# Shorter kernel tail using a ScalarE square root, with reordered Pool quad sums and earlier VectorE z cuts

A Trainium2 kernel in raw Bass, reviewed for correctness before it was run.

## The reference

~~~python
import numpy as np
import jax
import jax.numpy as jnp
def _softmax(x, axis=-1):
    return jax.nn.softmax(x, axis=axis)
def _gelu(x):
    return jax.nn.gelu(x, approximate=True)
def _silu(x):
    return jax.nn.silu(x)
def _sigmoid(x):
    return jax.nn.sigmoid(x)
def _layernorm(x, axis=-1, eps=1e-05):
    m = jnp.mean(x, axis=axis, keepdims=True)
    v = jnp.var(x, axis=axis, keepdims=True)
    return (x - m) / jnp.sqrt(v + eps)
def _scatter_add(tgt, idx, src, axis=0):
    return tgt.at[idx].add(src)
def _segment_sum(src, seg, n):
    return jax.ops.segment_sum(src, seg, n)
kernel_name = 'mk_seq_postln_d1_jaxref_r8_44db34'
def setup_inputs(seed: int=0):
    np.random.seed(seed)
    _w = jnp.asarray
    def _L0_attn_setup():
        import jax, jax.numpy as jnp
        import numpy as np
        B, T, H, S, F, G = (2, 256, 512, 128, 1248, 6)
        GRAD_ORDER_MIN = 4
        THD = 2.5
        key = jax.random.key(seed)
        ks = jax.random.split(key, 9)
        sc = 0.02
        hidden_states = jax.random.normal(ks[0], (B, T, H), jnp.float32)
        up_w = jax.random.normal(ks[1], (S, H), jnp.float32) * sc
        gate_w = jax.random.normal(ks[2], (S, H), jnp.float32) / np.sqrt(H)
        local_point = jax.random.normal(ks[3], (S,), jnp.float32)
        local_approx_output = jax.random.normal(ks[4], (H, S), jnp.float32) * sc
        fuse_weight = jax.random.normal(ks[5], (H, S, G), jnp.float32) * sc
        discount_factor = jnp.asarray(np.cumsum(np.log(np.arange(1, G + 1, dtype=np.float64))), jnp.float32)
        ffn_gate_w = jax.random.normal(ks[6], (F, H), jnp.float32) * sc
        ffn_up_w = jax.random.normal(ks[7], (F, H), jnp.float32) * sc
        ffn_down_w = jax.random.normal(ks[8], (H, F), jnp.float32) * sc
        return {'hidden_states': hidden_states, 'up_w': up_w, 'gate_w': gate_w, 'local_point': local_point, 'local_approx_output': local_approx_output, 'fuse_weight': fuse_weight, 'discount_factor': discount_factor, 'ffn_gate_w': ffn_gate_w, 'ffn_up_w': ffn_up_w, 'ffn_down_w': ffn_down_w}
    _L0_attn_in = _L0_attn_setup()
    def _L0_ffn_setup():
        import jax, jax.numpy as jnp
        import numpy as np
        DIM = 512
        INTER = 1792
        SPARSITY = 32
        RANK = 16
        key = jax.random.key(seed)
        ks = jax.random.split(key, 5)
        B, T = (32, 1)
        x = jax.random.normal(ks[0], (B, T, DIM), dtype=jnp.float32)
        c1_w = jax.random.normal(ks[1], (RANK, DIM), dtype=jnp.float32) * (1.0 / np.sqrt(DIM))
        c2_w = jax.random.normal(ks[2], (INTER, RANK), dtype=jnp.float32) * (1.0 / np.sqrt(RANK))
        w1 = jax.random.normal(ks[3], (INTER, DIM), dtype=jnp.float32) * (1.0 / np.sqrt(DIM))
        w2t = jax.random.normal(ks[4], (INTER, DIM), dtype=jnp.float32) * (1.0 / np.sqrt(INTER))
        return {'x': x, 'c1_w': c1_w, 'c2_w': c2_w, 'w1': w1, 'w2t': w2t}
    _L0_ffn_in = _L0_ffn_setup()
    _d = {'L0_attn_hidden_states': _L0_attn_in['hidden_states'], 'L0_attn_up_w': _L0_attn_in['up_w'], 'L0_attn_gate_w': _L0_attn_in['gate_w'], 'L0_attn_local_point': _L0_attn_in['local_point'], 'L0_attn_local_approx_output': _L0_attn_in['local_approx_output'], 'L0_attn_fuse_weight': _L0_attn_in['fuse_weight'], 'L0_attn_discount_factor': _L0_attn_in['discount_factor'], 'L0_attn_ffn_gate_w': _L0_attn_in['ffn_gate_w'], 'L0_attn_ffn_up_w': _L0_attn_in['ffn_up_w'], 'L0_attn_ffn_down_w': _L0_attn_in['ffn_down_w'], 'L0_ffn_c1_w': _L0_ffn_in['c1_w'], 'L0_ffn_c2_w': _L0_ffn_in['c2_w'], 'L0_ffn_w1': _L0_ffn_in['w1'], 'L0_ffn_w2t': _L0_ffn_in['w2t']}
    _x0 = _d['L0_attn_hidden_states']
    _d['L0_attn_hidden_states'] = jax.random.normal(jax.random.fold_in(jax.random.key(seed), 1), (2, 1024, 512), dtype=_x0.dtype)
    del _x0
    return _d
def reference(L0_attn_hidden_states, L0_attn_up_w, L0_attn_gate_w, L0_attn_local_point, L0_attn_local_approx_output, L0_attn_fuse_weight, L0_attn_discount_factor, L0_attn_ffn_gate_w, L0_attn_ffn_up_w, L0_attn_ffn_down_w, L0_ffn_c1_w, L0_ffn_c2_w, L0_ffn_w1, L0_ffn_w2t):
    def _L0_attn_ref(hidden_states, up_w, gate_w, local_point, local_approx_output, fuse_weight, discount_factor, ffn_gate_w, ffn_up_w, ffn_down_w):
        import jax, jax.numpy as jnp
        import numpy as np
        B, T, H, S, F, G = (2, 256, 512, 128, 1248, 6)
        GRAD_ORDER_MIN = 4
        THD = 2.5
        approx_up = hidden_states @ up_w.T
        gate_pre = hidden_states @ gate_w.T
        delta = gate_pre - local_point
        neg_factor = jnp.where(delta > 0, 1.0, -1.0).astype(hidden_states.dtype)
        delta_abs = jnp.abs(delta)
        log_delta = jnp.log(delta_abs)
        keep = (delta_abs <= THD).astype(hidden_states.dtype)
        approx_out = approx_up @ local_approx_output.T
        for idx in range(G):
            m = idx + 1
            dterm = jnp.exp(log_delta * m - discount_factor[idx])
            if m % 2 == 1:
                dterm = dterm * neg_factor
            tmp = dterm * approx_up
            if m > GRAD_ORDER_MIN:
                tmp = tmp * keep
            approx_out = approx_out + tmp @ fuse_weight[:, :, idx].T
        ffn_out = jax.nn.silu(hidden_states @ ffn_gate_w.T) * (hidden_states @ ffn_up_w.T) @ ffn_down_w.T
        return approx_out + ffn_out
    def _L0_ffn_ref(x, c1_w, c2_w, w1, w2t):
        import jax, jax.numpy as jnp
        import numpy as np
        DIM = 512
        INTER = 1792
        SPARSITY = 32
        RANK = 16
        B, T, M = x.shape
        xf = x.reshape(B * T, M)
        inter = xf @ c1_w.T @ c2_w.T
        n_blocks = INTER // SPARSITY
        blk = inter.reshape(B * T, n_blocks, SPARSITY)
        idx = jnp.argmax(blk, axis=-1) + jnp.arange(0, INTER, SPARSITY)
        w1_g = w1[idx]
        w2_g = w2t[idx]
        h = jax.nn.relu(jnp.einsum('bkm,bm->bk', w1_g, xf))
        out = jnp.einsum('bk,bkm->bm', h, w2_g)
        return out.reshape(B, T, M)
    x = L0_attn_hidden_states
    x = _layernorm(x + _L0_attn_ref(x, L0_attn_up_w, L0_attn_gate_w, L0_attn_local_point, L0_attn_local_approx_output, L0_attn_fuse_weight, L0_attn_discount_factor, L0_attn_ffn_gate_w, L0_attn_ffn_up_w, L0_attn_ffn_down_w), axis=-1)
    x = _layernorm(x + _L0_ffn_ref(x, L0_ffn_c1_w, L0_ffn_c2_w, L0_ffn_w1, L0_ffn_w2t), axis=-1)
    return x
_drawn_inputs = setup_inputs
def setup_inputs(seed=0):
    import zlib
    import numpy as np
    out = dict(_drawn_inputs(seed))
    spreads = {}
    factors = {}
    for name, (base, spread) in spreads.items():
        noise = np.random.default_rng([zlib.crc32(name.encode()), seed]).standard_normal(out[name].shape)
        drawn = base * np.exp(spread * noise) if base else spread * noise
        out[name] = jnp.asarray(drawn.astype(out[name].dtype))
    for name, factor in factors.items():
        out[name] = (out[name] * factor).astype(out[name].dtype)
    return out
~~~

## The kernel before

This version passed the check below.

Parts that the change does not touch are left out, as marked.

~~~python
from contextlib import ExitStack
import concourse.bass as bass
from concourse import mybir
F32 = mybir.dt.float32
F16 = mybir.dt.float16
BF16 = mybir.dt.bfloat16
I32 = mybir.dt.int32
U8 = mybir.dt.uint8
ALU = mybir.AluOpType
ACT = mybir.ActivationFunctionType
AX = mybir.AxisListType
P = 128
TOKENS, H, S, G = 2048, 512, 128, 6
F1, F2, RANK, SPARSITY = 1248, 1792, 16, 32
THD, EPS = 2.5, 1e-5
KC = H // P
GT = 512
GROUPS = TOKENS // GT
TPG = GT // P
C1 = -(-F1 // P)
C2 = F2 // P
U1, U2 = C1 // 2, C2 // 2
LATE = U2 - 2
BLOCKS = F2 // SPARSITY
COPIES = P // RANK
PICK_COLS = 448
PICKS = F2 // PICK_COLS
PB = PICK_COLS // SPARSITY
BPC = P // SPARSITY
# ... lines 30 to 32 left out
AUX_AT = W2_AT + C2 * W2_SLOT
AUX_WORDS = 2048
W1_AT = AUX_AT + AUX_WORDS
BIG_WORDS = W1_AT + C1 * W1_SLOT
TERMS = G + 1
RING = 3
XT_AT = W2_AT
FUSE_AT = XT_AT + 2 * KC * GT
UG_AT = FUSE_AT + (TERMS + 1) * H
TERM_AT = UG_AT + KC * 2 * S
THIRD_XT_AT = TERM_AT + TERMS * GT
assert THIRD_XT_AT + KC * GT <= W1_AT - W1_SLOT
TOP = 13
X1_SCALE = 2.0 ** 9
TOP2 = 12
HID_SCALE = 2.0 ** -17
CONST_COLS = 5 + SPARSITY + P
PEAK_PARTS = (2, 3, 6, 9, 10, 11, 12)
PEAK_X1, PEAK_W1, PEAK_W2 = 2, GROUPS + 1, GROUPS + 2
X_ORDER = (0, 3, 1, 2)
SPREAD_TILES = GROUPS * TPG
HT = GT // 2
KH = KC // 2
BLK = KH * P
QUAD = 4 * BLK
SLOT_S3, SLOT_S2, SLOT_S4, SLOT_S1 = range(4)
SLOT_T1, SLOT_T3, SLOT_T4, SLOT_T2 = range(4)
SPREAD_HALVES = ((0, 8), (8, C2))
SUM_JOBS = (("w", 0), ("w", 1), ("w", 2), ("x", 0, 0), ("x", 0, 1), ("w", 3), ("w", 4), ("w", 5), ("w", 6),
            ("x", 1, 0), ("x", 1, 1), ("x", 2, 0), ("x", 2, 1), ("x", 3, 0), ("x", 3, 1))
JOB_IN_SWIGLU = {9: 0, 12: 1, 14: 2, 17: 3, 18: 4, 19: 5}
JOB_IN_SPARSE = {0: 6, 2: 7, 3: 8, 4: 9, 5: 10, 10: 11, 12: 12, 17: 13, 19: 14}
Z_AT = {0: 11, 4: 12, 7: 13, 11: 14, 14: 15}
PICKS_AT = {2: (11, 0), 3: (11, 2), 5: (12, 0), 6: (12, 2), 9: (13, 0), 10: (13, 2), 12: (14, 0), 13: (14, 2), 16: (15, 0), 17: (15, 2)}
# ... lines 67 to 75 left out
def program(nc, x, x_t, ug_t, point, discount, fuse_t, w1_all, c1_t, c2_rep, w2_all, consts, out):
    ctx = ExitStack()
    with ctx:
        def sb(name, shape, dt):
            return ctx.enter_context(nc.sbuf_tensor(name, shape, dt))
        def sem(name):
            return ctx.enter_context(nc.semaphore(name))
# ... lines 83 to 171 left out
        TRIO = 3 * BLK
        SPREAD_AT = (W1_AT + 6 * W1_SLOT, W1_AT + 4 * W1_SLOT)
        X_SUMS_AT = (W1_AT + 8 * W1_SLOT, W1_AT + 2 * W1_SLOT)
        W_SUMS_AT = {3: W1_AT + 8 * W1_SLOT + 2 * QUAD, 4: W1_AT + 6 * W1_SLOT + 2 * QUAD, 5: W1_AT + 4 * W1_SLOT + 2 * TRIO,
# ... lines 176 to 198 left out
        spread_rows = nc.dram_tensor("spread_rows", [BLOCKS, SPREAD_TILES * P], F16).ap()
        def bank(name):
            return ctx.enter_context(nc.psum_tensor(name, [P, 512], F32))
# ... lines 202 to 204 left out
        HALF = H // 2
# ... lines 206 to 237 left out
        fuse_lo = sem("fuse_lo")
        vstep = sem("vstep")
        delta_ready, terms_ready, banks_added = sem("delta_ready"), sem("terms_ready"), sem("banks_added")
        term_scaled, fuse_scaled, c2_rest = sem("term_scaled"), sem("fuse_scaled"), sem("c2_rest")
        max_part, x_scaled, w_scaled, xlo_ready = sem("max_part"), sem("x_scaled"), sem("w_scaled"), sem("xlo_ready")
        w1_lo, w2_lo, swiglu_ready = sem("w1_lo"), sem("w2_lo"), sem("swiglu_ready")
        x1_ready, x1_lo, score_used = sem("x1_ready"), sem("x1_lo"), sem("score_used")
        z_cut = sem("z_cut")
        c1_scaled, c1_lo = sem("c1_scaled"), sem("c1_lo")
        f_scaled, t_scaled = sem("f_scaled"), sem("t_scaled")
        c2_stacked, rows_out = sem("c2_stacked"), sem("rows_out")
        rows_sized, last_row_out = sem("rows_sized"), sem("last_row_out")
        W1_BEFORE = 2
        W1_BEFORE_UP = {(0, 0): (2, 3), (0, 1): (3, 4), (1, 0): (4, 5), (1, 1): (5, 6), (2, 0): (6, 7), (2, 1): (7, 8), (3, 0): (9, 10)}
        W1_AFTER_UP = {(2, 1): (8, 9)}
        W2_PIECES = ((2, 5), (5, 8), (8, 12), (0, 2), (12, C2))
        W2_PLAN = (0, 1, 3, 4, 8, 9, 11, 13, C2)
        N1 = GROUPS * C1
        WARM = 7
        def added(phase, g, t):
            return TPG * (1 + GROUPS * phase) + TPG * g + (t + 1)
        FUSE_LOADS = ((0, 2), (2, 4), (4, 6), (6, TERMS))
        def u_bank(g):
            return (pa, pick_a)[g % 2]
        def delta_bank(g):
# ... lines 263 to 265 left out
        def _(sp):
# ... lines 267 to 288 left out
            def load_w1(i):
                sp.dma_start(w1_raw[:, i * half:(i + 1) * half], w1_all[:, i * half:(i + 1) * half]).then_inc(w1_in[i], 16)
            load_w1(0)
            sp.wait_ge(xlo_ready, 1)
# ... lines 293 to 319 left out
            def x1_arrived(i):
                sp.wait_ge(x1_turned, 32 * (i + 1))
                sp.sem_inc(x1t_ready, 1)
            def send(i, nxt=True):
                turn_z(i)
                if i:
# ... lines 326 to 329 left out
            def load_spread(g, h, blocks=range(BPC)):
# ... lines 331 to 334 left out
                for b in blocks:
                    sp.dma_start(dst[b * SPARSITY:(b + 1) * SPARSITY, :, :],
                                 src[b:b + 1, c0:c1, :].broadcast_to([SPARSITY, c1 - c0, GT])).then_inc(spread_in[g][h], 16)
            def store_rows(g):
                sp.wait_ge(rows_out, TPG * (g + 1))
                sp.dma_start(out[g * GT:(g + 1) * GT, :].rearrange("(t p) m -> p t m", p=P),
                             rows[:, g * TPG:(g + 1) * TPG, :]).then_inc(out_done, 16)
            LAST = GROUPS - 1
# ... lines 343 to 390 left out
        def _(pe):
# ... lines 392 to 399 left out
            def second_product(pair, j, weights, first, last, done=None, free=None, halved=False):
                for t in range(TPG):
                    if free is not None:
                        pe.wait_ge(banks_added, free(t))
                    if halved and t == TPG - 1:
                        if first:
                            pe.wait_ge(score_used, PICKS + GROUPS * TPG * PICKS)
                        for ap, wp in ((0, 0), (0, 1), (1, 0)):
                            for h, bank in enumerate(last_halves):
# ... lines 409 to 512 left out
            def z_product(tile, g, t, dst):
                def part(at):
                    if at < KC // 2:
                        return
                    if at == KC // 2:
                        pe.wait_ge(score_used, tile * PICKS + 3)
                        pe.wait_ge(x1t_ready, tile + 2)
                    for kc in range((at - KC // 2) * 2, (at - KC // 2) * 2 + 2):
# ... lines 521 to 528 left out
            def scores(tile, k, dst):
                if k == 0:
                    pe.wait_ge(z_turned, 16 * (tile + 1))
                elif k == 1:
                    pe.wait_ge(score_used, tile * PICKS + 4)
                else:
                    pe.wait_ge(score_used, tile * PICKS + (PICKS + k - 1))
                nc.tensor.matmul(dst[:, 0:PICK_COLS], z_stack, c2_stack[:, k * PICK_COLS:(k + 1) * PICK_COLS],
                                 start=True, stop=True).then_inc(score_ready, 1)
            def unit1(g, u, tile=None, own=None, start=False, converted=False, after_gate=None):
                for j in range(2):
# ... lines 540 to 545 left out
                    split_product(pa, lambda part: w1_part(s, 0, part), g,
                                  z_product(tile, *own, pick_a) if tile is not None and j == 0 else None).then_inc(gate_ready, 1)
                    if after_gate is not None and j == 0:
                        after_gate()
# ... lines 550 to 618 left out
            def seven_products(g, u, between):
                n = g * U2 + u
                lower, upper = slice(0, HT), slice(HT, GT)
                def w_block(c, half):
                    return lambda k, part: w2_part(2 * u + c, 0, part)((half * KH + k) * P, P)
                def w_sum(slot):
                    return lambda k, part: w_sum_block(u, slot, part)[:, k * P:(k + 1) * P]
                def x_block(half, side):
                    return lambda k, part: x_part16(g, part, half * KH + k, side * HT, HT)
                def x_sum(slot):
# ... lines 629 to 638 left out
                if u == 0:
                    pe.wait_ge(sums_lo, SUM_JOBS.index(("x", g, 1)) + 1)
                if g == 0:
                    pe.wait_ge(sums_lo, SUM_JOBS.index(("w", u)) + 1)
                block_product(pb[:, lower], w_sum(SLOT_S1), x_sum(SLOT_T1), True)
                block_product(pb[:, upper], w_sum(SLOT_S3), x_sum(SLOT_T3)).then_inc(p57_ready, 1)
# ... lines 645 to 656 left out
                block_product(pb[:, upper], w_block(1, 1), x_sum(SLOT_T4)).then_inc(p34_ready, 1)
            def unit2(g, u, kind):
                n = g * U2 + u
                tile = Z_AT.get(n)
# ... lines 661 to 683 left out
            def second_tile(u, t, bank, a=0, n=H, done=False):
# ... lines 685 to 690 left out
                if done:
                    mm.then_inc(sparse_ready, 1)
            unit2(3, 4, "none")
            for t in range(2):
# ... lines 695 to 711 left out
        def _(act):
            for kc in range(KC):
                act.dma_start(ug[:, kc * 2 * S:(kc + 1) * 2 * S], ug_t[:, kc * 2 * S:(kc + 1) * 2 * S]).then_inc(ug_in[kc], 16)
            for dst, src in ((point_sb[:, :], point), (disc_sb[:, :], discount)):
                act.dma_start(dst, src).then_inc(vectors_in, 16)
            act.wait_ge(vectors_in, 16 * 2)
            act.activation(factor, disc_sb[:, :], ACT.Exp, scale=-1.0).then_inc(factor_ready, 1)
            def fuse_high(m):
                if m:
                    act.wait_ge(fuse_lo, m)
                act.activation(fuse_part(m, 0), fuse_raw[m], ACT.Copy, scale=fuse_scale[:, m:m + 1]).then_inc(fuse_hi, 1)
            def x_hi(g, i):
                act.wait_ge(x_scaled, min(g + 1, GROUPS - 1))
                act.activation(xs[:, bass.ds(g * (2 * KC * GT), KC * GT)], xt[i], ACT.Copy,
                               scale=x_scale[:, bass.ds(g, 1)]).then_inc(xhi_ready, 1)
            def make_delta(g):
                act.wait_ge(delta_pre_ready, g + 1)
# ... lines 729 to 734 left out
                inv = last_inv if g == GROUPS - 1 else 1.0
                act.activation(delta_size, delta_bank(g)[:, :], ACT.Abs, bias=point_sb[:, 0:1], scale=inv).then_inc(delta_sized, 1)
                act.activation(delta_bank(g)[:, :], delta_bank(g)[:, :], ACT.Identity, bias=point_sb[:, 0:1],
                               scale=inv).then_inc(delta_ready, 1)
            def copy_sums(g, tiles=range(TPG)):
                for t in tiles:
                    act.wait_ge(taylor_ready, g * TPG + t + 1)
                    act.activation(rows[:, g * TPG + t, :], acc[t][:, :], ACT.Copy, scale=t_inv[:, g:g + 1]).then_inc(sum_copied, 1)
            def terms_high(g):
                act.wait_ge(u_ready, g + 1)
                act.wait_ge(term_scaled, g + 1)
                if g:
                    act.wait_ge(term_lo, g * TERMS + 1 - RING)
                act.activation(term[g * TERMS % RING], u_bank(g)[:, :], ACT.Copy, scale=t_in[:, g:g + 1]).then_inc(u_copied, 1)
                for m in range(TERMS):
                    n = g * TERMS + m
# ... lines 751 to 763 left out
                    if g == 1 and m == 1:
                        act.wait_ge(ug_scaled, 1)
                        act.activation(ug_part(0), ug, ACT.Copy, scale=ug_scale).then_inc(ug_hi, 1)
                    if g == 2 and m == 2:
                        x_hi(1, 1)
# ... lines 769 to 775 left out
            def w1_high(d0, d1):
                for d in range(d0, d1):
                    s = C1 - 1 - d
                    for k in range(3):
                        if d:
                            act.wait_ge(w1_lo, 3 * (d - 1) + k + 1)
                        act.activation(w1_part(s, k, 0)(0, H), w1_raw[:, s * W1_SLOT + k * H:s * W1_SLOT + (k + 1) * H],
                                       ACT.Copy, scale=w_scale[:, 0:1]).then_inc(w1_hi, 1)
            make_delta(0)
            act.wait_ge(fuse_scaled, 1)
# ... lines 786 to 791 left out
            act.wait_ge(c1_scaled, 1)
            act.activation(c1_hi_part, c1_raw, ACT.Copy, scale=c1_scale).then_inc(c1_hi, 1)
            act.wait_ge(c2_in, 16)
            act.activation(c2_round, c2_raw, ACT.Copy).then_inc(c2_cast, 1)
# ... lines 796 to 804 left out
            def swiglu(g, u, start=False, tile=None, slots=None):
                pair = g * U1 + u
                for j in range(2):
                    n = g * C1 + u * 2 + j
                    act.wait_ge(gate_ready, n + 1)
                    if not start:
                        act.wait_ge(act_lo, n - 1)
                    act.activation(act32[j], pa[:, :], ACT.Silu, scale=gate_out[:, bass.ds(g, 1)]).then_inc(silu_ready, 1)
                    if slots is not None:
                        slots(0, j)
# ... lines 815 to 820 left out
            def x1_high(tile):
                act.wait_ge(x1_ready, tile + 1)
                act.wait_ge(x1t_ready, tile + 1)
                act.activation(x1_part[0], rows[:, bass.ds(tile, 1), :].rearrange("p a m -> p (a m)"), ACT.Copy,
                               scale=X1_SCALE).then_inc(x1_hi, 1)
            def w2_high(c0, c1):
                act.wait_ge(w_scaled, 2)
                for c in range(c0, c1):
                    for k in range(2):
                        act.wait_ge(w2_lo, c * 2 + (k + 1))
                        act.activation(w2_part(c, k, 0)(0, H), big32[:, bass.ds(c * W2_SLOT + (W2_AT + W2_SHIFT + k * H), H)],
                                       ACT.Copy, scale=w_scale[:, 1:2]).then_inc(w2_hi, 1)
            def prepare(u):
                def go(at, j):
# ... lines 835 to 882 left out
            def hidden(g, u):
# ... lines 884 to 889 left out
                act.wait_ge(pa_masked, unit + 1)
                act.wait_ge(pb_masked, unit + 1)
                for j in range(2):
                    n = unit * 2 + j
                    act.wait_ge(act_lo, N1 + n - 1)
                    late = g == GROUPS - 1 and u >= LATE
                    act.activation(late_part(u, j, 0) if late else act_part(GROUPS * U1 + unit, j, 0), act32[j], ACT.Relu,
                                   scale=HID_SCALE)
                    act.activation(act32[j], act32[j], ACT.Relu, scale=HID_SCALE).then_inc(act_hi, 1)
            for g in range(GROUPS):
                for u in range(U2):
                    hidden(g, u)
            for t in range(TPG - 1):
                tile = (GROUPS - 1) * TPG + t
                act.wait_ge(rows_sized, max(t, 1))
                act.activation(rows[:, tile, :], rows[:, tile, :], ACT.Identity, bias=row_shift[:, t:t + 1],
                               scale=y[:, t:t + 1]).then_inc(rows_out, 1)
        @block.gpsimd
        def _(pool):
            def low(pair, j, n):
                pool.wait_ge(act_hi, n + 1)
                nc.gpsimd.tensor_tensor(act_part(pair, j, 1), act32[j], act_part(pair, j, 0), ALU.subtract).then_inc(act_lo, 1)
            def terms_low(g):
                for m in range(0 if g else 1, TERMS):
                    n = g * TERMS + m
                    pool.wait_ge(term_hi, n + 1)
                    nc.gpsimd.tensor_tensor(term_part(m, 1), term[n % RING], term_part(m, 0), ALU.subtract).then_inc(term_lo, 1)
            def add_rows(g):
                pool.wait_ge(sum_copied, (g + 1) * TPG)
                pool.dma_start(rows[:, g * TPG:(g + 1) * TPG, :],
                               x[g * GT:(g + 1) * GT, :].rearrange("(t p) m -> p t m", p=P),
                               accum_op=ALU.add).then_inc(rows_in[g], 16)
            for g in range(GROUPS):
                terms_low(g)
                if g:
                    add_rows(g - 1)
            for j in range(2):
                low(0, j, j)
            add_rows(GROUPS - 1)
            steps = Steps(pool, pool_step)
            step, settle = steps.did, steps.settle
            blocks = [quad[:, i * BLK:(i + 1) * BLK] for i in range(4)]
            def raise_quad(i):
                kind, at, *k = SUM_JOBS[i]
                if kind == "w" and at == 3 or kind == "x" and at == 0:
                    pool.wait_ge(gate_ready, (GROUPS - 1) * C1 + 5)
                elif kind == "w" and at == 4:
                    pool.wait_ge(gate_ready, (GROUPS - 1) * C1 + 7)
                elif kind == "w" and at > 4:
                    pool.wait_ge(gate_ready, (GROUPS - 1) * C1 + 9)
                elif kind == "x":
                    pool.wait_ge(p1_ready, 1)
                    if at >= 2:
                        pool.wait_ge(p34_ready, (at - 1) * U2)
                if kind == "w":
                    pool.wait_ge(w2_lo, 2 * C2 + 4)
                    pairs = [[w2_part(2 * at + c, 0, part)(0, H) for part in range(2)] for c in range(2)]
                else:
                    pool.wait_ge(x1t_ready, (at + 1) * TPG + 1)
                    pairs = [[x_part16(at, part, half * KH + k[0]) for part in range(2)] for half in range(2)]
                if i:
                    pool.wait_ge(sums_lo, i)
                if kind == "w":
                    step(nc.gpsimd.tensor_tensor(quad[:, BLK:3 * BLK], *pairs[0], ALU.add))
                    for b, at_block in enumerate((0, 3)):
                        step(nc.gpsimd.tensor_tensor(blocks[at_block], *[half[:, b * BLK:(b + 1) * BLK] for half in pairs[1]], ALU.add))
                else:
                    for h in range(2):
                        step(nc.gpsimd.tensor_tensor(quad[:, h * 2 * BLK:(h + 1) * 2 * BLK], *pairs[h], ALU.add))
                settle()
                if kind == "w":
                    step(nc.gpsimd.tensor_tensor(blocks[3], blocks[0], blocks[3], ALU.add))
                    settle()
                    step(nc.gpsimd.tensor_tensor(blocks[0], blocks[1], blocks[0], ALU.subtract))
                    settle()
                    step(nc.gpsimd.tensor_tensor(blocks[1], blocks[3], blocks[1], ALU.subtract))
                    settle()
                    nc.gpsimd.tensor_tensor(blocks[2], blocks[2], blocks[1], ALU.subtract).then_inc(quad_ready, 1)
                else:
                    step(nc.gpsimd.tensor_tensor(blocks[0], blocks[1], blocks[0], ALU.subtract))
                    settle()
                    step(nc.gpsimd.tensor_tensor(blocks[1], blocks[3], blocks[1], ALU.subtract))
# ... lines 972 to 979 left out
                    nc.gpsimd.tensor_tensor(w_sum_block(at, SLOT_S3, 1), quad[:, 0:BLK], w_sum_block(at, SLOT_S3, 0), ALU.subtract)
                    nc.gpsimd.tensor_tensor(w_trio(at, 1), quad[:, BLK:QUAD], w_trio(at, 0), ALU.subtract).then_inc(sums_lo, 1)
                else:
                    nc.gpsimd.tensor_tensor(x_sums(at, k[0], 1), quad[:, :], x_sums(at, k[0], 0), ALU.subtract).then_inc(sums_lo, 1)
            def add_products(n):
                pool.wait_ge(p57_taken, n + 1)
                if n:
                    pool.wait_ge(pa_masked, n)
                nc.gpsimd.tensor_tensor(p1_and_57[:, HT:GT], p57_kept[:, 0:HT], p57_kept[:, HT:GT], ALU.add).then_inc(p57_added, 1)
            for u in range(1, GROUPS * U1):
                low(u, 0, u * 2)
                if u in JOB_IN_SWIGLU:
                    raise_quad(JOB_IN_SWIGLU[u])
                    lower_quad(JOB_IN_SWIGLU[u])
                low(u, 1, u * 2 + 1)
            for n in range(GROUPS * U2):
                g, u = n // U2, n % U2
                add_products(n)
                if n - 1 in JOB_IN_SPARSE:
                    lower_quad(JOB_IN_SPARSE[n - 1])
                if n in JOB_IN_SPARSE:
                    raise_quad(JOB_IN_SPARSE[n])
                for j in range(2):
                    m = N1 + n * 2 + j
                    if g == GROUPS - 1 and u >= LATE:
                        pool.wait_ge(act_hi, m + 1)
                        nc.gpsimd.tensor_tensor(late_part(u, j, 1), act32[j], late_part(u, j, 0), ALU.subtract).then_inc(act_lo, 1)
                    else:
                        low(GROUPS * U1 + n, j, m)
        @block.vector
        def _(dve):
            v = nc.vector
            steps = Steps(dve, vstep)
            step, settle = steps.did, steps.settle
            dve.sem_inc(banks_added, TPG * (1 + GROUPS))
            dve.sem_inc(score_used, PICKS)
            dve.sem_inc(w2_lo, 4)
            def power_scales(m, e, s, inv, signal, top=TOP):
                m, e, s, inv = (a.bitcast(I32) for a in (m, e, s, inv))
                step(v.tensor_scalar(e, m, 0x7F800000, None, ALU.bitwise_and))
                settle()
                step(v.tensor_scalar(e, e, float((127 - 40) << 23), float((127 + 40) << 23), ALU.max, ALU.min))
                settle()
                step(v.tensor_scalar(inv, e, float(-(top << 23)), None, ALU.add))
                v.tensor_scalar(s, e, -1.0, float((254 + top) << 23), ALU.mult, ALU.add).then_inc(signal, 1)
            def take_tile(tile, t, scalar):
                r = rows[:, bass.ds(tile, 1), :].rearrange("p a m -> p (a m)")
                v.scalar_tensor_tensor(out=r, in0=acc[t][:, :], scalar=scalar, in1=r,
                                       op0=ALU.mult, op1=ALU.add).then_inc(banks_added, 1)
            def peaks(i, n, src):
                dve.wait_ge(peak_ready, i + 1)
                step(v.tensor_reduce(peak[:, 0:n], src[:, 0:n * P].rearrange("p (n k) -> p n k", n=n), axis=AX.X, op=ALU.max))
# ... lines 1032 to 1035 left out
            def rest_c2():
                dve.wait_ge(c2_cast, 1)
                v.scalar_tensor_tensor(out=c2_raw, in0=c2_round, scalar=c2_later, in1=c2_raw,
                                       op0=ALU.mult, op1=ALU.add).then_inc(c2_rest, 1)
            def stack_c2():
                dve.wait_ge(c2_cast, 2)
                v.scalar_tensor_tensor(out=c2_stack[:, :], in0=c2_round, scalar=c2_last, in1=c2_raw,
                                       op0=ALU.mult, op1=ALU.add).then_inc(c2_stacked, 1)
            def w1_max(i):
                dve.wait_ge(w1_in[i // 3], 16)
# ... lines 1046 to 1095 left out
            def x_whole(g):
                settle()
                v.tensor_reduce(x_part[:, g:g + 1], x_quarter, axis=AX.X, op=ALU.max).then_inc(max_part, 1)
            def x_max(g):
                for kc in range(KC):
# ... lines 1101 to 1106 left out
            def size_ug():
                v.tensor_reduce(ug_max, ug, axis=AX.X, op=ALU.max, apply_absolute_value=True).then_inc(max_part, 1)
            def scale_ug():
                power_scales(peak[:, 2:3], ug_exp, ug_scale, ug_inv, ug_scaled)
# ... lines 1111 to 1237 left out
            dve.wait_ge(small_in, 16)
            v.tensor_reduce(c1_part, c1_raw.rearrange("p k r -> p (k r)"), axis=AX.X, op=ALU.max, apply_absolute_value=True).then_inc(max_part, 1)
            size_ug()
            scale_terms(1)
# ... lines 1242 to 1268 left out
            settle()
            v.tensor_reduce(w_part[:, 0:1], w1_part_max, axis=AX.X, op=ALU.max).then_inc(max_part, 1)
            scale_phase1()
            w1_low(0, 1)
# ... lines 1273 to 1281 left out
            def row(g, t):
                return rows[:, bass.ds(g * TPG + t, 1), :].rearrange("p a m -> p (a m)")
            def take(g, ready, scalar, tiles=range(TPG)):
                for t in tiles:
                    dve.wait_ge(ready, g * TPG + (t + 1))
                    take_tile(g * TPG + t, t, scalar)
            def moments(g, phase, tiles=range(TPG)):
                for t in tiles:
                    dve.wait_ge(banks_added, added(phase, g, t))
# ... lines 1291 to 1296 left out
            def normalise(g, signal, tiles=range(TPG), low=None, mask=None):
# ... lines 1298 to 1320 left out
                for t in tiles:
# ... lines 1322 to 1325 left out
                    if t == 1 and mask is not None:
                        mask_hidden(*mask)
            def size_rows(t0, t1, scaled=None):
                at = slice(t0, t1)
                ve_, y_, ya_, half = ve[:, at], y[:, at], ya[:, at], spare[:, at]
# ... lines 1331 to 1341 left out
                settle()
                step(v.scalar_tensor_tensor(out=y_, in0=ya_, scalar=5.0, in1=y_, op0=ALU.add, op1=ALU.mult))
                settle()
                step(v.tensor_tensor(ya_, y_, y_, ALU.mult))
                settle()
                step(v.tensor_tensor(ya_, ya_, half, ALU.mult))
                settle()
                step(v.scalar_tensor_tensor(out=y_, in0=ya_, scalar=1.5 * CUBE, in1=y_, op0=ALU.add, op1=ALU.mult))
                settle()
                if scaled is not None:
                    v.scalar_tensor_tensor(out=row_shift[:, at], in0=mv[:, at, 0], scalar=-1.0, in1=y_,
                                           op0=ALU.mult, op1=ALU.mult).then_inc(scaled, 1)
            CUBE = 3.0 / 8.0
            def x1_low(tile):
                dve.wait_ge(x1_hi, tile + 1)
                v.scalar_tensor_tensor(out=x1_part[1], in0=rows[:, bass.ds(tile, 1), :].rearrange("p a m -> p (a m)"),
                                       scalar=X1_SCALE, in1=x1_part[0], op0=ALU.mult, op1=ALU.subtract).then_inc(x1_lo, 1)
            def cut_z(tile, src):
                dve.wait_ge(z_ready, tile + 1)
                def pieces(a, n):
                    return z_split[:, a * RANK:(a + n) * RANK].rearrange("p (n r) -> p n r", r=RANK)
                def wide(z, n):
                    return z.unsqueeze(1).broadcast_to([P, n, RANK])
                step(v.tensor_reduce(z_sum, src[:, 0:2 * RANK].rearrange("p (a r) -> p r a", a=2), axis=AX.X, op=ALU.add))
                settle()
                step(v.tensor_copy(pieces(0, 3), wide(z_sum, 3)))
                settle()
                step(v.tensor_tensor(z_rest, z_sum, z_split[:, 0:RANK], ALU.subtract))
                settle()
                step(v.tensor_copy(pieces(3, 3), wide(z_rest, 3)))
                settle()
                v.tensor_tensor(pieces(6, 2), wide(z_rest, 2), pieces(3, 2), ALU.subtract).then_inc(z_cut, 1)
            def pick(tile, k, src):
                q = tile * PICKS + k
                b = k % 2
                s = src[:, 0:PICK_COLS].rearrange("p (b j) -> p b j", j=SPARSITY)
                h = hit[b].rearrange("p (b j) -> p b j", j=SPARSITY)
                r = rank[b].rearrange("p (b j) -> p b j", j=SPARSITY)
                dve.wait_ge(score_ready, q + 1)
                step(v.tensor_reduce(block_max[b], s, axis=AX.X, op=ALU.max))
                settle()
                v.tensor_tensor(h, s, block_max[b].unsqueeze(2).broadcast_to([P, PB, SPARSITY]), ALU.is_equal).then_inc(score_used, 1)
                dve.wait_ge(score_used, PICKS + q + 1)
                step(v.tensor_tensor(r, h, rev_wide[:, :].rearrange("p (b j) -> p b j", j=SPARSITY), ALU.mult))
                settle()
                last = v.tensor_reduce(winner[:, bass.ds((tile % 2) * P + k * PB, PB)], r, axis=AX.X, op=ALU.max)
                if k == PICKS - 1:
                    last.then_inc(winner_ready, 1)
                else:
                    step(last)
            def w2_low(c0, c1):
                dve.wait_ge(w_scaled, 2)
                for c in range(c0, c1):
                    for k in range(2):
                        dve.wait_ge(w2_hi, c * 2 + (k + 1))
                        v.scalar_tensor_tensor(out=w2_part(c, k, 1)(0, H), in0=big32[:, bass.ds(c * W2_SLOT + (W2_AT + W2_SHIFT + k * H), H)],
                                               scalar=w_scale[:, 1:2], in1=w2_part(c, k, 0)(0, H),
                                               op0=ALU.mult, op1=ALU.subtract).then_inc(w2_lo, 1)
            def w2_max(i):
                dve.wait_ge(w2_in[i], 16)
                c0, c1 = W2_PIECES[i]
                step(v.tensor_reduce(w2_part_max[:, i:i + 1], w2_raw[:, c0 * W2_SLOT:c1 * W2_SLOT], axis=AX.X,
                                     op=ALU.max, apply_absolute_value=True))
            def w2_peak():
                settle()
                v.tensor_reduce(w_part[:, 2:3], w2_part_max, axis=AX.X, op=ALU.max).then_inc(max_part, 1)
            def scale_phase2():
                peaks(PEAK_W2, 1, pick_b)
# ... lines 1410 to 1434 left out
                        w2_max(4)
                        w2_peak()
                    if u == U1 - 1:
                        w2_low(W2_PLAN[2 * j + 1], W2_PLAN[2 * j + 2])
            for j in range(2):
                w2_low(W2_PLAN[4 + 2 * j], W2_PLAN[5 + 2 * j])
                swiglu(1, 0, j)
                w2_low(W2_PLAN[5 + 2 * j], W2_PLAN[6 + 2 * j])
            dve.wait_ge(w2_lo, 2 * C2 + 4)
            step(v.tensor_scalar(winner.rearrange("p (a c) -> p a c", a=2), ident32.unsqueeze(1).broadcast_to([P, 2, P]),
                                 0.0, None, ALU.mult))
            def unit1(g, u, tile, nxt=None):
                cut_z(tile, pick_a)
                swiglu(g, u, 0)
                if nxt is not None:
                    x1_low(nxt)
                pick(tile, 0, pick_a)
                pick(tile, 1, pick_b)
                pick(tile, 2, pick_a)
                swiglu(g, u, 1)
                if nxt is not None:
                    pick(tile, 3, pick_b)
            def first_unit1(g, last=None, halves=False):
                if halves:
                    swiglu(g, 1, 0)
                    moments(g - 1, 1, (0, 1))
                    normalise(g - 1, x1_ready, (0, 1), low=g * TPG - TPG)
                    swiglu(g, 1, 1)
                    moments(g - 1, 1, (2, 3))
                    normalise(g - 1, x1_ready, (2, 3))
                    return
                moments(g - 1, 1)
                swiglu(g, 1, 0)
                normalise(g - 1, x1_ready, low=g * TPG - TPG)
# ... lines 1469 to 1518 left out
                    pick(tile, k, pick_a)
                    pick(tile, k + 1, pick_b)
                if n == 0:
                    take(GROUPS - 1, down_ready, down_out[:, GROUPS - 1:GROUPS])
                elif n == 1:
                    moments(GROUPS - 1, 1)
                    normalise(GROUPS - 1, x1_ready, mask=(g, u + 1))
                elif u == 0:
                    take(g - 1, sparse_ready, hid_out)
                elif u == 1:
                    moments(g - 1, 2)
                    normalise(g - 1, rows_out, mask=(g, u + 1))
            for t in range(TPG - 1):
                take(3, sparse_ready, hid_out, [t])
                moments(3, 2, [t])
                if t:
                    size_rows((0, t)[t > 1], t + 1, rows_sized)
            last_row = rows[:, GROUPS * TPG - 1, :]
            for h, bank in enumerate(last_halves):
                r = last_row[:, h * HALF:(h + 1) * HALF]
                dve.wait_ge(sparse_ready, GROUPS * TPG + h)
                v.scalar_tensor_tensor(out=r, in0=bank, scalar=hid_out, in1=r, op0=ALU.mult, op1=ALU.add).then_inc(banks_added, 1)
                dve.wait_ge(banks_added, added(2, GROUPS - 1, TPG - 1) + h)
                step(v.bn_stats(stats[:, TPG - 2 + h, :], r))
            settle()
            step(v.bn_aggr(mv[:, TPG - 1, :], small[:, (TPG - 2) * 6:TPG * 6]))
            size_rows(TPG - 1, TPG)
            v.tensor_scalar(row(3, TPG - 1), row(3, TPG - 1), mv[:, TPG - 1, 0:1], y[:, TPG - 1:TPG],
                            ALU.subtract, ALU.mult).then_inc(last_row_out, 1)
INPUTS = ["x", "x_t", "ug_t", "point", "discount", "fuse_t", "w1_all", "c1_t", "c2_rep", "w2_all", "consts"]
def constants():
    import numpy as np
    c = np.zeros((P, CONST_COLS), np.float32)
    for p in range(P):
        piece = p // RANK
        for at, cut in ((0, piece // 3), (2, piece % 3)):
            c[p, at] = -1.0 if cut >= 1 else 0.0
            c[p, at + 1] = -1.0 if cut == 2 else 0.0
    c[:, 4] = SPARSITY - np.arange(P) % SPARSITY
# ... lines 1558 to 1560 left out
def kernel(L0_attn_hidden_states, L0_attn_up_w, L0_attn_gate_w, L0_attn_local_point, L0_attn_local_approx_output,
# ... lines 1562 to 1568 left out
    X = a(L0_attn_hidden_states).reshape(TOKENS, H)
# ... lines 1570 to 1581 left out
    arrays = {
# ... lines 1583 to 1586 left out
        "discount": np.tile(a(L0_attn_discount_factor).reshape(1, G), (P, 1)),
# ... lines 1588 to 1590 left out
        "c2_rep": np.tile(a(L0_ffn_c2_w).T, (COPIES, 1)),
# ... lines 1592 to 1596 left out
    args = [nc.dram_tensor(f"in_{k}", arrays[k].shape, F32, kind="ExternalInput").ap() for k in INPUTS]
    args.append(nc.dram_tensor("out_0", (TOKENS, H), F32, kind="ExternalOutput").ap())
# ... lines 1599 to 1602 left out
~~~

## The change

The change shortens the serial end of the kernel. The last two row tiles share one sizing pass: ScalarE supplies the square root, with its table loaded ahead by a throwaway activation, and VectorE refines the reciprocal with one Newton step. In the sparse phase Pool does the first additions of a quad job before the unit's low parts and the rest after them, so the low parts are not held up. VectorE splits `pick` so that the next tile's z pieces can be cut before the last ranking, in units where Pool also carries a sum job.

~~~diff
--- before.py
+++ after.py
@@ -246,8 +246,9 @@
         c1_scaled, c1_lo = sem("c1_scaled"), sem("c1_lo")
         f_scaled, t_scaled = sem("f_scaled"), sem("t_scaled")
         c2_stacked, rows_out = sem("c2_stacked"), sem("rows_out")
         rows_sized, last_row_out = sem("rows_sized"), sem("last_row_out")
+        ve_ready, root_ready = sem("ve_ready"), sem("root_ready")
         W1_BEFORE = 2
         W1_BEFORE_UP = {(0, 0): (2, 3), (0, 1): (3, 4), (1, 0): (4, 5), (1, 1): (5, 6), (2, 0): (6, 7), (2, 1): (7, 8), (3, 0): (9, 10)}
         W1_AFTER_UP = {(2, 1): (8, 9)}
         W2_PIECES = ((2, 5), (5, 8), (8, 12), (0, 2), (12, C2))
@@ -898,13 +899,20 @@
                     act.activation(act32[j], act32[j], ACT.Relu, scale=HID_SCALE).then_inc(act_hi, 1)
             for g in range(GROUPS):
                 for u in range(U2):
                     hidden(g, u)
-            for t in range(TPG - 1):
+            def scale_row(t):
                 tile = (GROUPS - 1) * TPG + t
-                act.wait_ge(rows_sized, max(t, 1))
                 act.activation(rows[:, tile, :], rows[:, tile, :], ACT.Identity, bias=row_shift[:, t:t + 1],
                                scale=y[:, t:t + 1]).then_inc(rows_out, 1)
+            act.activation(silu_first, disc_sb[:, 0:1], ACT.Sqrt, scale=0.0)
+            act.wait_ge(rows_sized, 1)
+            scale_row(0)
+            scale_row(1)
+            act.wait_ge(ve_ready, 1)
+            act.activation(ya[:, 2:TPG], ve[:, 2:TPG], ACT.Sqrt).then_inc(root_ready, 1)
+            act.wait_ge(rows_sized, 2)
+            scale_row(2)
         @block.gpsimd
         def _(pool):
             def low(pair, j, n):
                 pool.wait_ge(act_hi, n + 1)
@@ -928,9 +936,9 @@
             add_rows(GROUPS - 1)
             steps = Steps(pool, pool_step)
             step, settle = steps.did, steps.settle
             blocks = [quad[:, i * BLK:(i + 1) * BLK] for i in range(4)]
-            def raise_quad(i):
+            def merge_halves(i):
                 kind, at, *k = SUM_JOBS[i]
                 if kind == "w" and at == 3 or kind == "x" and at == 0:
                     pool.wait_ge(gate_ready, (GROUPS - 1) * C1 + 5)
                 elif kind == "w" and at == 4:
@@ -955,8 +963,10 @@
                         step(nc.gpsimd.tensor_tensor(blocks[at_block], *[half[:, b * BLK:(b + 1) * BLK] for half in pairs[1]], ALU.add))
                 else:
                     for h in range(2):
                         step(nc.gpsimd.tensor_tensor(quad[:, h * 2 * BLK:(h + 1) * 2 * BLK], *pairs[h], ALU.add))
+            def raise_quad(i):
+                kind = SUM_JOBS[i][0]
                 settle()
                 if kind == "w":
                     step(nc.gpsimd.tensor_tensor(blocks[3], blocks[0], blocks[3], ALU.add))
                     settle()
@@ -988,8 +998,9 @@
                 nc.gpsimd.tensor_tensor(p1_and_57[:, HT:GT], p57_kept[:, 0:HT], p57_kept[:, HT:GT], ALU.add).then_inc(p57_added, 1)
             for u in range(1, GROUPS * U1):
                 low(u, 0, u * 2)
                 if u in JOB_IN_SWIGLU:
+                    merge_halves(JOB_IN_SWIGLU[u])
                     raise_quad(JOB_IN_SWIGLU[u])
                     lower_quad(JOB_IN_SWIGLU[u])
                 low(u, 1, u * 2 + 1)
             for n in range(GROUPS * U2):
@@ -997,16 +1008,18 @@
                 add_products(n)
                 if n - 1 in JOB_IN_SPARSE:
                     lower_quad(JOB_IN_SPARSE[n - 1])
                 if n in JOB_IN_SPARSE:
-                    raise_quad(JOB_IN_SPARSE[n])
+                    merge_halves(JOB_IN_SPARSE[n])
                 for j in range(2):
                     m = N1 + n * 2 + j
                     if g == GROUPS - 1 and u >= LATE:
                         pool.wait_ge(act_hi, m + 1)
                         nc.gpsimd.tensor_tensor(late_part(u, j, 1), act32[j], late_part(u, j, 0), ALU.subtract).then_inc(act_lo, 1)
                     else:
                         low(GROUPS * U1 + n, j, m)
+                if n in JOB_IN_SPARSE:
+                    raise_quad(JOB_IN_SPARSE[n])
         @block.vector
         def _(dve):
             v = nc.vector
             steps = Steps(dve, vstep)
@@ -1350,8 +1363,25 @@
                 settle()
                 if scaled is not None:
                     v.scalar_tensor_tensor(out=row_shift[:, at], in0=mv[:, at, 0], scalar=-1.0, in1=y_,
                                            op0=ALU.mult, op1=ALU.mult).then_inc(scaled, 1)
+            def size_last_rows(t0, t1, scaled):
+                at = slice(t0, t1)
+                ve_, y_, ya_, half = ve[:, at], y[:, at], ya[:, at], spare[:, at]
+                settle()
+                v.tensor_scalar(ve_, mv[:, at, 1], EPS, None, ALU.add).then_inc(ve_ready, 1)
+                step(v.tensor_scalar(half, mv[:, at, 1], EPS, -0.5, ALU.add, ALU.mult))
+                dve.wait_ge(root_ready, 1)
+                step(v.reciprocal(y_, ya_))
+                settle()
+                step(v.tensor_tensor(ya_, y_, y_, ALU.mult))
+                settle()
+                step(v.tensor_tensor(ya_, ya_, half, ALU.mult))
+                settle()
+                step(v.scalar_tensor_tensor(out=y_, in0=ya_, scalar=1.5, in1=y_, op0=ALU.add, op1=ALU.mult))
+                settle()
+                v.scalar_tensor_tensor(out=row_shift[:, at], in0=mv[:, at, 0], scalar=-1.0, in1=y_,
+                                       op0=ALU.mult, op1=ALU.mult).then_inc(scaled, 1)
             CUBE = 3.0 / 8.0
             def x1_low(tile):
                 dve.wait_ge(x1_hi, tile + 1)
                 v.scalar_tensor_tensor(out=x1_part[1], in0=rows[:, bass.ds(tile, 1), :].rearrange("p a m -> p (a m)"),
@@ -1370,26 +1400,33 @@
                 settle()
                 step(v.tensor_copy(pieces(3, 3), wide(z_rest, 3)))
                 settle()
                 v.tensor_tensor(pieces(6, 2), wide(z_rest, 2), pieces(3, 2), ALU.subtract).then_inc(z_cut, 1)
-            def pick(tile, k, src):
+            def find_hits(tile, k, src):
                 q = tile * PICKS + k
                 b = k % 2
                 s = src[:, 0:PICK_COLS].rearrange("p (b j) -> p b j", j=SPARSITY)
                 h = hit[b].rearrange("p (b j) -> p b j", j=SPARSITY)
-                r = rank[b].rearrange("p (b j) -> p b j", j=SPARSITY)
                 dve.wait_ge(score_ready, q + 1)
                 step(v.tensor_reduce(block_max[b], s, axis=AX.X, op=ALU.max))
                 settle()
                 v.tensor_tensor(h, s, block_max[b].unsqueeze(2).broadcast_to([P, PB, SPARSITY]), ALU.is_equal).then_inc(score_used, 1)
+            def rank_hits(tile, k):
+                q = tile * PICKS + k
+                b = k % 2
+                h = hit[b].rearrange("p (b j) -> p b j", j=SPARSITY)
+                r = rank[b].rearrange("p (b j) -> p b j", j=SPARSITY)
                 dve.wait_ge(score_used, PICKS + q + 1)
                 step(v.tensor_tensor(r, h, rev_wide[:, :].rearrange("p (b j) -> p b j", j=SPARSITY), ALU.mult))
                 settle()
                 last = v.tensor_reduce(winner[:, bass.ds((tile % 2) * P + k * PB, PB)], r, axis=AX.X, op=ALU.max)
                 if k == PICKS - 1:
                     last.then_inc(winner_ready, 1)
                 else:
                     step(last)
+            def pick(tile, k, src):
+                find_hits(tile, k, src)
+                rank_hits(tile, k)
             def w2_low(c0, c1):
                 dve.wait_ge(w_scaled, 2)
                 for c in range(c0, c1):
                     for k in range(2):
@@ -1443,18 +1480,22 @@
             dve.wait_ge(w2_lo, 2 * C2 + 4)
             step(v.tensor_scalar(winner.rearrange("p (a c) -> p a c", a=2), ident32.unsqueeze(1).broadcast_to([P, 2, P]),
                                  0.0, None, ALU.mult))
             def unit1(g, u, tile, nxt=None):
-                cut_z(tile, pick_a)
+                if g * U1 + u - 1 not in JOB_IN_SWIGLU or u == 2:
+                    cut_z(tile, pick_a)
                 swiglu(g, u, 0)
                 if nxt is not None:
                     x1_low(nxt)
                 pick(tile, 0, pick_a)
                 pick(tile, 1, pick_b)
                 pick(tile, 2, pick_a)
                 swiglu(g, u, 1)
                 if nxt is not None:
-                    pick(tile, 3, pick_b)
+                    find_hits(tile, 3, pick_b)
+                    if g * U1 + u in JOB_IN_SWIGLU:
+                        cut_z(nxt, pick_a)
+                    rank_hits(tile, 3)
             def first_unit1(g, last=None, halves=False):
                 if halves:
                     swiglu(g, 1, 0)
                     moments(g - 1, 1, (0, 1))
@@ -1527,23 +1568,24 @@
                     take(g - 1, sparse_ready, hid_out)
                 elif u == 1:
                     moments(g - 1, 2)
                     normalise(g - 1, rows_out, mask=(g, u + 1))
-            for t in range(TPG - 1):
+            for t in range(2):
                 take(3, sparse_ready, hid_out, [t])
                 moments(3, 2, [t])
-                if t:
-                    size_rows((0, t)[t > 1], t + 1, rows_sized)
+            size_rows(0, 2, rows_sized)
+            take(3, sparse_ready, hid_out, [2])
+            moments(3, 2, [2])
             last_row = rows[:, GROUPS * TPG - 1, :]
             for h, bank in enumerate(last_halves):
                 r = last_row[:, h * HALF:(h + 1) * HALF]
                 dve.wait_ge(sparse_ready, GROUPS * TPG + h)
                 v.scalar_tensor_tensor(out=r, in0=bank, scalar=hid_out, in1=r, op0=ALU.mult, op1=ALU.add).then_inc(banks_added, 1)
                 dve.wait_ge(banks_added, added(2, GROUPS - 1, TPG - 1) + h)
-                step(v.bn_stats(stats[:, TPG - 2 + h, :], r))
+                step(v.bn_stats(stats[:, h, :], r))
             settle()
-            step(v.bn_aggr(mv[:, TPG - 1, :], small[:, (TPG - 2) * 6:TPG * 6]))
-            size_rows(TPG - 1, TPG)
+            step(v.bn_aggr(mv[:, TPG - 1, :], small[:, 0:2 * 6]))
+            size_last_rows(2, TPG, rows_sized)
             v.tensor_scalar(row(3, TPG - 1), row(3, TPG - 1), mv[:, TPG - 1, 0:1], y[:, TPG - 1:TPG],
                             ALU.subtract, ALU.mult).then_inc(last_row_out, 1)
 INPUTS = ["x", "x_t", "ug_t", "point", "discount", "fuse_t", "w1_all", "c1_t", "c2_rep", "w2_all", "consts"]
 def constants():
~~~

## The check

The check is the build for the chip, then a run in the instruction-level simulator with its race detector on. The run must end, and the outputs must be finite and agree with the reference within bounds. The ways it can end:

A. it passes
B. a data race: two accesses to the same memory (SBUF, PSUM or DRAM) that nothing orders, a PSUM bank conflict among them
C. a semaphore race: a wait that different increments can meet, or an increment or clear that is not ordered with a wait and can change what the wait sees
D. deadlock or hang: instructions wait on each other for ever, whether the build finds the cycle, the simulator stops, or the run times out
E. NaN or inf turns up in an output or on the way
F. wrong values: finite, but they differ from the reference by more than the check allows
G. a read of memory that was never written or still holds another tile's data, or an access out of bounds
H. the build refuses the kernel: no space, an operand or instruction that the hardware rules do not allow, or a check of the builder such as low-precision accumulation
I. the chip stops the program with an error

## The review, before the run

**Early z cuts (highest risk).** `U1` is 5, so keys 9, 12, 14, 17, 18, 19 of `JOB_IN_SWIGLU` are units (1,4), (2,2), (2,4), (3,2), (3,3), (3,4).
- Units (2,0), (2,3), (3,0), (3,3), (3,4) skip their own cut. The preceding unit is a keyed one, and it cuts if `nxt` is given there. The units with u = 2 always cut for themselves; their predecessors 6, 11 and 16 are not keys anyway.
- Unit (3,4) is the doubtful one. It handles tile 10, and key 19 makes it run `cut_z(nxt, pick_a)` whenever `nxt` is set.
- Tile 11 belongs to sparse unit 0 (`Z_AT = {0: 11`), whose VectorE code is left out and unchanged. If that call passes 11, tile 11 is cut twice. The second cut would rewrite `z_split` while the z transfer may read it, and `z_cut` would run one ahead.
- The call is not shown. Safety requires it to pass no `nxt`. The explicit u == 2 guard suggests the boundaries were considered.

**Cyclic wait from the early cut.**
- `cut_z(T+1)` waits for `z_ready`. PE's `z_product` needs `score_used >= (T+1)*PICKS+3`. With the initial 4 that is three finds of tile T, already done.
- It also needs the x1 transfer. `send` calls `turn_z(i)` before its `if i:` part, so delaying `winner_ready` of tile T should not hold back z of T+1.
- `rank_hits` waits for `PICKS + q + 1`, which its own find supplied. `hit[1]` is untouched in between unless it aliases the z scratch.

**Pool order.**
- `merge_halves(i)` keeps `wait_ge(sums_lo, i)`, so `quad` is free when it is written.
- `raise_quad` begins with `settle()`, which covers the merge steps across the interposed `low` calls. `lower_quad` still runs one unit later.
- `quad_ready` now follows `low(n)`, which needs ScalarE's `act_hi` of unit n. If the hidden head of `hidden` casts job n before that unit's Relu, Pool and ScalarE deadlock. Casting job n−1 there, matching Pool's `lower_quad(JOB_IN_SPARSE[n - 1])`, is safe and the more natural reading.
- PE deadlines hold: job 6 (`w`,4) is lowered at unit 1 and used at 4; job 8 is lowered at 4 and used at 6; job 14 is lowered at 20 and used at 21.

**Tail handshake.**
- After `settle()`, VectorE writes `ve[:, 2:4]` and raises `ve_ready`. ScalarE waits for 1, writes `ya[:, 2:4]` and raises `root_ready`. VectorE waits for 1 before `reciprocal`. The chain has no cycle.
- Earlier VectorE uses of `ya` precede that settle. `half` is a step settled before use.
- `rows_sized` gets two increments, against waits of 1 and 2. `rows_out` still gets three from ScalarE, in tile order.
- `banks_added` reaches 20 + 16 + 12 + 3 = 51 before the last row, and its halves wait for 52 and 53. Unchanged.
- `bn_stats` for the halves moves to slots 0 and 1, whose readers finished before `size_rows(0, 2)`. `small[:, 0:2 * 6]` matches, and slot 2 stays free for tile 2's aggregation.
- `row_shift[:, 2:4]` now writes column 3, which the old tail did not. Its declared width is not shown; `TPG` columns is likely.

**Numerics.**
- y = 1/sqrt(ve), then y·(1.5 − 0.5·ve·y²), is the right Newton step with `half` = −0.5·(var + EPS).
- The Trainium skill page "ScalarE: Activation LUTs" gives sqrt a loose budget but measures at most 58 ULP on [1,2). One step removes such an error.
- The throwaway `Sqrt` takes 0·disc, giving sqrt(0), which is finite. The same page says cheap functions sit in every table set, so the `Identity` rows that follow are unaffected.

**Build.** There are two more semaphores against the 256 on the core, of which some are reserved. `ve` and `ya` must be defined outside the VectorE block, as `y` already is.

Least trusted place: `cut_z(nxt, pick_a)` in unit (3,4), for tile 11.

Chances: A 52%, B 21%, C 2%, D 14%, E 1%, F 4%, G 2%, H 3%, I 1%.

Forecast: A.

## The result

The version failed with a data race.

~~~text
RaceCondition: Single-core race (core 0)
WRITE(big) without proper synchronization with prior op READ(big) that updates z_turned to 192, but this WRITE only waited on z_turned >= 176. The prior op is SDMA packets on HWDGE queue of SP (qSPDynamicHW) engines 0,1,2,3,4,5,6,7,8,9,10,11,12,13,14,15 (#89 on engine 0).
Prior Instruction I-226 :  SP DmaTransposeAnt wait:S[z_cut]>=12 out=[dt.bfloat16@big_set+30208:[[63488, 128], [1, 128]]] in=[dt.bfloat16@big_set+29952:[[63488, 128], [1, 128]]] tile_src_rows=16 tile_src_cols=128  update:S[z_turned]+=16
Current Instruction I-7766 : DVE TensorCopy wait:S[vstep]>=345 out=[dt.bfloat16@big_set+29952:[[63488, 128], [1, 48]]] in=[dt.float32@big_set+14848:[[31744, 128], [0, 3], [1, 16]]]  update:S[vstep]++1
~~~

## The repair

A later version passed the same check. Against the failing version:

~~~diff
--- before.py
+++ after.py
@@ -898,19 +898,19 @@
                                    scale=HID_SCALE)
                     act.activation(act32[j], act32[j], ACT.Relu, scale=HID_SCALE).then_inc(act_hi, 1)
             for g in range(GROUPS):
                 for u in range(U2):
                     hidden(g, u)
             def scale_row(t):
                 tile = (GROUPS - 1) * TPG + t
                 act.activation(rows[:, tile, :], rows[:, tile, :], ACT.Identity, bias=row_shift[:, t:t + 1],
                                scale=y[:, t:t + 1]).then_inc(rows_out, 1)
-            act.activation(silu_first, disc_sb[:, 0:1], ACT.Sqrt, scale=0.0)
+            act.activation(c1_inv, disc_sb[:, 0:1], ACT.Sqrt, scale=0.0)
             act.wait_ge(rows_sized, 1)
             scale_row(0)
             scale_row(1)
             act.wait_ge(ve_ready, 1)
             act.activation(ya[:, 2:TPG], ve[:, 2:TPG], ACT.Sqrt).then_inc(root_ready, 1)
             act.wait_ge(rows_sized, 2)
             scale_row(2)
         @block.gpsimd
         def _(pool):
@@ -1486,19 +1486,19 @@
                 swiglu(g, u, 0)
                 if nxt is not None:
                     x1_low(nxt)
                 pick(tile, 0, pick_a)
                 pick(tile, 1, pick_b)
                 pick(tile, 2, pick_a)
                 swiglu(g, u, 1)
                 if nxt is not None:
                     find_hits(tile, 3, pick_b)
-                    if g * U1 + u in JOB_IN_SWIGLU:
+                    if g * U1 + u in JOB_IN_SWIGLU and g * U1 + u < GROUPS * U1 - 1:
                         cut_z(nxt, pick_a)
                     rank_hits(tile, 3)
             def first_unit1(g, last=None, halves=False):
                 if halves:
                     swiglu(g, 1, 0)
                     moments(g - 1, 1, (0, 1))
                     normalise(g - 1, x1_ready, (0, 1), low=g * TPG - TPG)
                     swiglu(g, 1, 1)
                     moments(g - 1, 1, (2, 3))
~~~

## Which parts matter

Each of these was run through the same check:

- only the part of the repair at lines 907 to 907 (from `act.activation(silu_first, disc_sb[:, 0:1], ACT.Sqrt, scale=0.0)`) of the failing version: failed with a data race, as before
- only the part of the repair at lines 1495 to 1495 (from `if g * U1 + u in JOB_IN_SWIGLU:`) of the failing version: failed with a data race ("RaceCondition: Single-core race (core 0) / WRITE(small) without proper synchronization with prior op WRITE(small) which is Activation instruction #452, but this WRITE is only synchronized with Activation instructions through #451. / Prior Instruction I-5875 : ACT Activation out=[dt.float32@small_set+43:[[44, 128], [1, 1]]] in=[dt.float32@disc_sb_set:[[6, 128], [1, 1]], 0, 0, 0] func=ActivationFunctionType.Sqrt ")

## Why

**The reported race: tile 11's z pieces are cut twice.** The change moves a tile's cut to the end of the preceding unit when Pool carries a sum job there:

`if g * U1 + u in JOB_IN_SWIGLU:`
`cut_z(nxt, pick_a)`

Its partner is a skip at the top of the next `unit1`:

`if g * U1 + u - 1 not in JOB_IN_SWIGLU or u == 2:`

`C1` is 10 and `U1` is 5, so the `unit1` numbers end at 19, which is unit (3,4). Key 19 is in `JOB_IN_SWIGLU`, but no `unit1` follows it. Tile 11 belongs to sparse unit 0 (`Z_AT = {0: 11`), whose own cut the change does not remove. So the moved cut is added to the old one.

**How the message follows.**
1. In unit (3,4) VectorE handles tile 10. Its picks wait on `score_ready`, and PE's `scores` waits for `z_turned` 16 × 11 = 176 before tile 10's first score. VectorE is therefore ordered after 176.
2. The early cut of tile 11 raises `z_cut` to 12. SP's transpose, waiting for `z_cut` ≥ 12, reads the 128 columns at offset 29952 and takes `z_turned` to 16 × 12 = 192.
3. The sparse code cuts tile 11 again. The wait on `z_ready` is already met. The copy into `pieces(0, 3)` writes 3 × 16 = 48 columns at the same offset 29952. Nothing has ordered VectorE after 192, because tile 11's scores come later. That is the write the tool names.

A genuine cut of tile 12 would come after tile 11's picks, and so after 192. The number 176 therefore points to a second cut of tile 11. Normally the scores of tile n−1 order the cut of tile n after the earlier transpose.

The extra cut also leaves `z_cut` one ahead. If the next transpose waits for 13, as 12 for tile 11 suggests, that wait no longer proves tile 12 was cut.

**A second race lay behind it.** The throwaway `act.activation(silu_first, disc_sb[:, 0:1], ACT.Sqrt, scale=0.0)` writes column 43 of `small`. With only line 1495 repaired, the check fails with a write-write race on `small` against that Sqrt. It is Activation #452, and the other writer is ordered only through #451. Nothing waits on the Sqrt before the other write.

**The repair.** `and g * U1 + u < GROUPS * U1 - 1` excludes unit 19, so tile 11 is cut once, by the sparse code. This removes the duplicate and with it the count that ran ahead. Writing `c1_inv` instead of `silu_first` takes the Sqrt's output out of the bytes the other writer uses. Each is a cure rather than a silencing: with both, the check finds no unordered access.

The runs of parts show that both are needed. Line 907 alone leaves the race as before; line 1495 alone uncovers the second. The split of `raise_quad`, `size_last_rows` and the moved statistics slots stay unchanged in the passing version, so none of them needed mending. Whether one of them holds the other write to column 43 is not shown.

**Not settled.** The sparse cut of tile 11 and the bank it reads are in lines left out. So are the call with `nxt` and the layout of `small`. The excerpt does not name the second writer of column 43.

## On a chip

Yes, probably: the check found nothing that orders the second cut after the transpose's read, and the skill page "DMA: Bandwidth & Descriptors" makes the completion semaphore the ordering a kernel has. If both cuts write the same values the overlap may do nothing, but `z_cut` running one ahead could let tile 12's transpose read stale z pieces; this is reasoned from the code and was not run. What the unordered write to column 43 of `small` would damage is not shown.

## The review in hindsight

The review named the cause of the reported race: "If that call passes 11, tile 11 is cut twice", with the overwritten `z_split` and a `z_cut` one ahead. It even called that place the least trusted, yet forecast A. The step that failed was "The explicit u == 2 guard suggests the boundaries were considered." That guard concerns different units and says nothing of the last one.

The call is left out, but visible lines pointed to `nxt` being set. The fourth pick of a tile in `unit1` runs only under `if nxt is not None:`, and `PICKS_AT` begins at `(11, 0)`, so tile 10's fourth pick most likely happens in unit (3,4) with `nxt` present. `x1_low(nxt)` is likewise the visible source of tile 11's low part, which its z product in sparse unit 0 should need. The change removed a cut only inside `unit1`, so key 19 gained one without losing one.

For the second race, the review checked that the throwaway Sqrt is finite and never asked who else writes its destination. The overlap with column 43 could not be read from the printed lines, but the Sqrt visibly raises no semaphore.

## What to carry to other kernels

When work is moved from the start of one trip to the end of the previous one, pair every added call with the call it replaces, the last trip before a new phase included. A duplicate can rewrite a buffer still in flight and push its counter ahead of later waits. A throwaway instruction still writes: find every other user of its destination and what orders them. After one race is repaired, run again, because a second can stand behind it.
